# A change to a kernel

A Trainium2 kernel in raw Bass. Each change is traced through the code before it is run; then its result is given, and at the end why.

## The inputs

From the reference program:

~~~python
kernel_name = 'mk_adj_resnorm_d4_adj_r2_248b52'
~~~

The reference program's inputs, by name, type and shape:

~~~text
x: float32 [64, 128, 128]
adj: float32 [128, 128]
L0_gnn_Wg0: float32 [128, 128]
L0_gnn_bg0: float32 [128]
L0_gnn_Wg1: float32 [128, 128]
L0_gnn_bg1: float32 [128]
L0_gnn_Wih: float32 [4, 512, 128]
L0_gnn_Whh: float32 [4, 512, 128]
L0_gnn_bih: float32 [4, 512]
L0_gnn_bhh: float32 [4, 512]
L1_gnn_W1: float32 [256, 128]
L1_gnn_b1: float32 [256]
L1_gnn_g1: float32 [256]
L1_gnn_be1: float32 [256]
L1_gnn_W2: float32 [128, 256]
L1_gnn_b2: float32 [128]
L1_gnn_g2: float32 [128]
L1_gnn_be2: float32 [128]
L2_gnn_W_lin: float32 [128, 128]
L2_gnn_W_val: float32 [128, 128]
L2_gnn_a: float32 [4, 32]
L2_gnn_W_out: float32 [128, 128]
L2_gnn_src: int32 [256]
L2_gnn_dst: int32 [256]
L3_gnn_W1: float32 [128, 256]
L3_gnn_W2: float32 [256, 512]
L3_gnn_W3: float32 [512, 128]
~~~

## The kernel

This version passes the check below. Parts that the changes do not touch are left out, as marked.

~~~python
from contextlib import ExitStack
import concourse.bass as bass
from concourse import mybir
F32 = mybir.dt.float32
F32R = mybir.dt.float32r
I32 = mybir.dt.int32
ALU = mybir.AluOpType
ACT = mybir.ActivationFunctionType
B, T, D = 64, 128, 128
GB = 4
GN = GB * T
NG = B // GB
# ... lines 13 to 21 left out
HI, LO = 0, 1
# ... lines 23 to 27 left out
LATE = dict(QV=(0, 256), L3W1=(256, 512), L3W2=(512, 1536))
# ... lines 29 to 40 left out
def hold(pool, sem, value, passed):
    if not isinstance(value, int) or value > 0:
# ... lines 43 to 55 left out
def live(i, behind):
    return not isinstance(i, int) or 0 <= i - behind < NG
def wait(eng, sem, value):
    if not isinstance(value, int) or value > 0:
        eng.wait_ge(sem, value)
def group4(ap):
    return [ap[:, b * 128:(b + 1) * 128] for b in range(GB)]
def mm3(nc, out, wh, wl, xh, xl, start, stop):
    nc.tensor.matmul(out, wh, xh, start=start, stop=False)
    nc.tensor.matmul(out, wh, xl, start=False, stop=False)
    return nc.tensor.matmul(out, wl, xh, start=False, stop=stop)
def mm_each(nc, out, data, w):
    for o, x in zip(group4(out), group4(data)):
        last = nc.tensor.matmul(o, x, w, start=True, stop=True)
    return last
def take_hi(nc, out, psum, func=ACT.Copy):
    return nc.scalar.activation(out, psum, func)
def take_lo(nc, out, psum, hi, relu=False):
    if relu:
        return nc.vector.scalar_tensor_tensor(out=out, in0=psum, scalar=0.0, in1=f32(hi), op0=ALU.max, op1=ALU.subtract)
    return nc.vector.tensor_tensor(out, psum, f32(hi), ALU.subtract)
class Mem:
    pass
def build(nc, x, xt, adj, gnn_w, lstm_w, whole_w, late_w, vecs, bg0, bg1, src, dst, out):
    with ExitStack() as ctx:
        m = Mem()
        def sb(name, shape, dt=F32):
            return ctx.enter_context(nc.sbuf_tensor(name, shape, dt))
        m.X = sb("X", [128, B, D])
        m.ident = sb("ident", [128, 128])
# ... lines 86 to 91 left out
        m.late = sb("late", [128, 2, LATE_COLS], F32R)
# ... lines 93 to 104 left out
        m.ps = ctx.enter_context(nc.psum_tensor("ps", [128, 8, 512], F32))
        with ExitStack() as hctx:
            m.lstm = hctx.enter_context(nc.sbuf_tensor("lstm", [128, 2, LSTM_COLS], F32R))
            m.H = hctx.enter_context(nc.sbuf_tensor("H", [128, 2, B, T], F32R))
            with ExitStack() as actx:
# ... lines 110 to 113 left out
                m.rowsum4 = actx.enter_context(nc.sbuf_tensor("rowsum4", [128, GN], F32R))
                m.xt = actx.enter_context(nc.sbuf_tensor("xt", [128, 2, GN], F32))
                setup(nc, m, xt, adj, gnn_w, lstm_w, vecs, bg0, bg1, src, dst)
                l0_gnn(nc, m, xt, late_w)
            l0_lstm(nc, m, x, whole_w)
            l0_residual(nc, m)
        with nc.sbuf_tensor("pre1", [128, 2, B, T], F32) as m.pre1, nc.sbuf_tensor("pre2", [128, B, T], F32) as m.pre2:
# ... lines 121 to 123 left out
def setup(nc, m, xt, adj, gnn_w, lstm_w, vecs, bg0, bg1, src, dst):
    with ExitStack() as ctx:
        def sb(name, shape, dt=F32):
            return ctx.enter_context(nc.sbuf_tensor(name, shape, dt))
        def sem(name):
            return ctx.enter_context(nc.semaphore(name))
# ... lines 130 to 160 left out
        ps = m.ps
        with nc.Block() as block:
            @block.sync
            def _(sp):
# ... lines 165 to 169 left out
                for k, ids in enumerate((src, dst)):
                    sp.dma_start(row_i[:, k, :], ids.partition_broadcast(128)).then_inc(loaded, 16)
                    sp.dma_start(col_i[:, k, :], ids.rearrange("(n a) -> n a", a=ET)).then_inc(loaded, 16)
                for g in range(2):
                    sp.dma_start(m.xt[:, g, :], xt[:, g * GN:(g + 1) * GN]).then_inc(x_landed, 16)
# ... lines 175 to 177 left out
            def _(pool):
                chain = Chain(pool, made)
                chain(nc.gpsimd.memset(m.ident[:, :], 0.0))
                chain(nc.gpsimd.affine_select(out=m.ident[:, :], in_=m.ident[:, :], compare_op=ALU.not_equal, fill=1.0,
# ... lines 182 to 198 left out
            def _(v):
# ... lines 200 to 205 left out
                chain(nc.vector.tensor_tensor(m.wg1[:, LO, :], w1, f32(m.wg1[:, HI, :]), ALU.subtract))
                chain(nc.vector.tensor_tensor(m.adj2[:, :], adj_t, adj_t, ALU.mult))
                chain(nc.vector.tensor_copy(m.adj2s[:, HI, :], m.adj2[:, :]))
                chain(nc.vector.tensor_tensor(m.adj2s[:, LO, :], m.adj2[:, :], f32(m.adj2s[:, HI, :]), ALU.subtract))
                chain(nc.vector.tensor_tensor(m.lbias[:, :], m.vec[:, V_BIH:V_BIH + 16], m.vec[:, V_BHH:V_BHH + 16], ALU.add))
                chain(nc.vector.tensor_scalar(m.abd[:, :], m.abd[:, :], m.vec[:, V_A:V_A + 1], None, ALU.mult))
                chain(nc.vector.tensor_tensor(anorm[:, 0, :], adjn[:, :], m.ident[:, :], ALU.add))
                chain(nc.vector.tensor_tensor(anorm[:, 1, :], adj_t, m.ident[:, :], ALU.add))
                chain(nc.vector.reduce_sum(sums[:, 0:1], anorm[:, 0, :], mybir.AxisListType.X))
                chain(nc.vector.reduce_sum(sums[:, 1:2], anorm[:, 1, :], mybir.AxisListType.X))
                chain(nc.vector.tensor_tensor(half[:, :], anorm[:, 0, :], m.ident[:, :], ALU.mult))
                chain(nc.vector.reduce_sum(sums[:, 2:3], half[:, :], mybir.AxisListType.X))
# ... lines 218 to 249 left out
                chain(nc.vector.reduce_sum(edge_adj[:, :], perm[:, :, 0:128], mybir.AxisListType.X))
# ... lines 251 to 258 left out
                chain(nc.vector.tensor_copy(masks[:, 0:1], m.ident[:, 0:1]))
                chain(nc.vector.tensor_tensor(masks[:, 0:1], masks[:, 0:1], m.ident[:, 1:2], ALU.add))
                chain(nc.vector.tensor_tensor(masks[:, 2:3], m.ident[:, 0:1], m.ident[:, 2:3], ALU.add))
                v.wait_ge(pe, 6)
                chain(nc.vector.tensor_copy(rs[:, HI, :], ps[:, 4, 0:128]))
                chain(nc.vector.tensor_tensor(rs[:, LO, :], ps[:, 4, 0:128], f32(rs[:, HI, :]), ALU.subtract))
                chain(nc.vector.tensor_scalar(mix[:, 0, :], f32(rs[:, LO, :]), m.ident[:, 2:3], None, ALU.mult))
# ... lines 266 to 270 left out
                chain(nc.vector.tensor_tensor(bgs[:, LO, :], bg1b[:, :], f32(bgs[:, HI, :]), ALU.subtract))
                chain(nc.vector.tensor_scalar(mix[:, 1, :], f32(bgs[:, LO, :]), m.ident[:, 1:2], None, ALU.mult))
# ... lines 273 to 281 left out
            def _(t_):
# ... lines 283 to 289 left out
                for k in range(2):
                    for t in range(ET):
                        last = nc.tensor.transpose(ps[:, 1, (k * ET + t) * 128:(k * ET + t + 1) * 128],
                                                   onehot[:, k, t * 128:(t + 1) * 128], m.ident[:, :])
# ... lines 294 to 299 left out
                for t in range(ET):
                    last = nc.tensor.matmul(ps[:, 5, t * 128:(t + 1) * 128], bcast[:, 0, t, :], m.ident[:, :], start=True,
# ... lines 302 to 304 left out
                nc.tensor.transpose(ps[:, 3, 0:128], half[:, :], m.ident[:, :]).then_inc(pe, 1)
                nc.tensor.matmul(ps[:, 4, 0:128], ones[:, :], m.gnn[:, GNN["adjT"][0]:GNN["adjT"][1]], start=True,
                                 stop=True).then_inc(pe, 1)
def l0_gnn(nc, m, xt, late_w):
    with ExitStack() as ctx:
        def sb(name, shape, dt=F32):
            return ctx.enter_context(nc.sbuf_tensor(name, shape, dt))
        def sem(name):
            return ctx.enter_context(nc.semaphore(name))
        xw = sb("a_xw", [128, GN])
        h = sb("a_h", [128, GN])
        ah = sb("a_ah", [128, 2, GN], F32R)
# ... lines 317 to 324 left out
        later = m.late[:, :, :].rearrange("p k (g c) -> p k g c", g=NG)
        xtd = xt.rearrange("p (g c) -> p g c", c=GN)
        ps = m.ps
        w0, adj_t = [m.gnn[:, GNN[n][0]:GNN[n][1]] for n in ("Wg0", "adjT")]
        DEPTH = 3
        with nc.Block() as block:
            @block.sync
            def _(sp):
                sp.dma_start(late_raw[:, :, :].rearrange("p g c -> p (g c)"), late_w).then_inc(m.w_landed, 16)
                def slot(i, parity):
                    if not isinstance(i, int) or 2 <= i < NG:
                        sp.wait_ge(prod[0], i - 1)
                        sp.dma_start(m.xt[:, parity, :], xtd[:, i, :]).then_inc(landed[parity], 16)
# ... lines 338 to 341 left out
            def _(pe):
                def slot(i, parity):
                    if live(i, 3):
                        pe.wait_ge(ah_lo, i - 2)
                        wait(pe, H_lo, i - 3)
                        nc.tensor.matmul(ps[:, 3, :], m.biasrow[:, :], m.rowsum4[:, :], start=True, stop=False)
                        mm3(nc, ps[:, 3, :], m.wg1[:, HI, :], m.wg1[:, LO, :], ah[:, HI, :], ah[:, LO, :], False,
# ... lines 349 to 355 left out
                    if live(i, 0):
                        wait(pe, landed[parity], 8 * (i - parity))
                        mm_each(nc, ps[:, 0, :], m.xt[:, parity, :], w0).then_inc(prod[0], 1)
                slots(pe, DEPTH, slot)
            @block.scalar
            def _(act):
                def slot(i, parity):
                    if live(i, 3):
                        act.wait_ge(prod[3], i - 2)
                        take_hi(nc, H[:, HI, i - 3, :], ps[:, 3, :], ACT.Relu).then_inc(H_hi, 1)
                    if live(i, 2):
                        act.wait_ge(prod[2], i - 1)
                        take_hi(nc, ah[:, HI, :], ps[:, 2, :]).then_inc(ah_hi, 1)
# ... lines 369 to 373 left out
            def _(v):
                def slot(i, parity):
                    if live(i, 3):
                        v.wait_ge(H_hi, i - 2)
                        take_lo(nc, H[:, LO, i - 3, :], ps[:, 3, :], H[:, HI, i - 3, :], relu=True).then_inc(H_lo, 1)
                    if live(i, 2):
                        v.wait_ge(ah_hi, i - 1)
                        take_lo(nc, ah[:, LO, :], ps[:, 2, :], ah[:, HI, :]).then_inc(ah_lo, 1)
                    if live(i, 3):
                        if isinstance(i, int) and i == 3:
# ... lines 384 to 386 left out
                    if live(i, 0):
                        wait(v, prod[1], i)
# ... lines 389 to 395 left out
            def _(pool):
                def slot(i, parity):
                    if live(i, 3):
                        hold(pool, w_hi, i - 2, passed)
                        for w, raw in ((lstm, lraw), (later, late_raw)):
                            last = nc.gpsimd.tensor_tensor(w[:, LO, i - 3, :], raw[:, i - 3, :],
# ... lines 402 to 404 left out
def l0_lstm(nc, m, x, whole_w):
    with ExitStack() as ctx:
        def sb(name, shape, dt=F32):
            return ctx.enter_context(nc.sbuf_tensor(name, shape, dt))
# ... lines 409 to 416 left out
        ps = m.ps
        gate_prod, gate_act, cell_done, tanh_done, h_raw, h_hi, h_done, H_done, own, passed = [
            ctx.enter_context(nc.semaphore(f"b_{n}")) for n in ("gate_prod", "gate_act", "cell", "tanh", "h_raw", "h_hi", "h", "H", "own", "passed")]
        class Loop:
            def __init__(self, p, before):
# ... lines 422 to 431 left out
                self.before = before
                self.kept, self.ends = self.steps - 2, 2
                self.step0 = before.step0 + before.steps * before.turns if before else 0
                self.gate0 = before.gate0 + before.per * before.turns if before else 0
                self.kept0 = before.kept0 + before.kept * before.turns if before else 0
                self.end0 = before.end0 + before.ends * before.turns if before else 0
                self.own0 = before.own0 + before.own_at[-1] * before.turns if before else 0
                self.H = m.H[:, :, :, 0:self.nw * p].rearrange("a k (i q b) (w j) -> a k i q b w j", q=2, b=self.nb, j=p)
            def cols(self, ap):
                return ap.rearrange("a (b w) -> a b w", w=self.nw)
            def step(self, i, k):
                return self.steps * i + (self.step0 + k)
            def gate(self, i, k):
                return self.per * i + (self.gate0 + self.ahead[k])
            def own(self, i, k):
                return self.own_at[-1] * i + (self.own0 + self.own_at[k + 1])
            def last(self, i, k):
                if k:
                    return self, i, k - 1
                if isinstance(i, int) and i == 0:
                    return self.before and (self.before, self.before.turns - 1, self.before.steps - 1)
                return self, i - 1, self.steps - 1
        loops = []
        for p in range(1, SKIPS + 1):
            loops.append(Loop(p, loops[-1] if loops else None))
        def all_steps(eng, body):
            for L in loops:
                for k in range(L.steps):
                    body(L, 0, k)
                with eng.Fori(1, L.turns) as i:
                    for k in range(L.steps):
                        body(L, i, k)
        with nc.Block() as block:
            @block.sync
            def _(sp):
                sp.dma_start(m.whole[:, :], whole_w).then_inc(x_landed, 16)
                for k in range(4):
                    c = slice(k * B // 4, (k + 1) * B // 4)
                    sp.dma_start(m.X[:, c, :], x[c].rearrange("b n d -> n b d")).then_inc(x_landed, 16)
                sp.wait_ge(x_landed, 16 * 5)
            @block.gpsimd
            def _(pool):
                def cut(L, i, k):
                    s, q = L.order[k]
                    if s == L.p - 1:
                        hi_, lo_ = [L.H[:, j, i, q, :, :, s] for j in (HI, LO)]
                        hold(pool, h_hi, L.step(i, k) + 1, passed)
                        nc.gpsimd.tensor_tensor(lo_, L.cols(hf[:, q, 0:L.n]), f32(hi_), ALU.subtract).then_inc(H_done, 1)
                all_steps(pool, cut)
            @block.tensor
            def _(pe):
                def step(L, i, k):
                    s, q = L.order[k]
                    first = isinstance(i, int) and k < 2
# ... lines 486 to 493 stand in the diff
                    W = m.lstm[:, :, :].rearrange("a k (p w g c) -> a k p w g c", p=SKIPS, w=2, g=4)
                    xh, xl = [L.H[:, j, i, q, :, :, s] for j in (HI, LO)]
                    for g in L.gates[k]:
                        out_ = L.cols(ps[:, 4 * q + g, 0:L.n])
                        last = mm3(nc, out_, W[:, HI, L.p - 1, 0, g, :], W[:, LO, L.p - 1, 0, g, :], xh, xl, True, s == 0)
# ... lines 499 to 504 stand in the diff
                                hs[:, q, HI, 0:L.n], hs[:, q, LO, 0:L.n], False, True).then_inc(gate_prod, 1)
                all_steps(pe, step)
            @block.scalar
            def _(act):
                def tanh_cell(L, i, k):
                    q = L.order[k][1]
                    act.wait_ge(cell_done, L.step(i, k) + 1)
# ... lines 512 to 522 stand in the diff
                                             ACT.Tanh if g == 2 else ACT.Sigmoid,
                                             bias=m.lbias[:, col:col + 1]).then_inc(gate_act, 1)
                    if k == 0 and L.last(i, k):
                        tanh_cell(*L.last(i, k))
                all_steps(act, step)
                L = loops[-1]
                tanh_cell(L, L.turns - 1, L.steps - 1)
            @block.vector
            def _(v):
                def state(L, i, k):
                    s, q = L.order[k]
                    v.wait_ge(tanh_done, L.step(i, k) + 1)
                    if k < 2:
                        wait(v, H_done, L.ends * i + (L.end0 + k - 1))
                    nc.vector.tensor_tensor(hf[:, q, 0:L.n], gates[:, q, 3, 0:L.n], tanc[:, q, 0:L.n],
                                            ALU.mult).then_inc(h_raw, 1)
                    if s == L.p - 1:
                        hi_, lo_ = [L.H[:, j, i, q, :, :, s] for j in (HI, LO)]
                        new = L.cols(hf[:, q, 0:L.n])
                    else:
                        hi_, lo_ = [hs[:, q, j, 0:L.n] for j in (HI, LO)]
                        new = hf[:, q, 0:L.n]
                    v.wait_ge(h_raw, L.step(i, k) + 1)
                    nc.vector.tensor_copy(hi_, new).then_inc(h_hi, 1)
                    if s < L.p - 1:
                        v.wait_ge(h_hi, L.step(i, k) + 1)
                        nc.vector.tensor_tensor(lo_, new, f32(hi_), ALU.subtract).then_inc(h_done, 1)
                def step(L, i, k):
                    s, q = L.order[k]
                    i_, f_, g_ = [gates[:, q, g, 0:L.n] for g in range(3)]
                    c_ = cell[:, q, 0:L.n]
                    v.wait_ge(gate_act, L.gate(i, k) + 2)
                    if s == 0:
                        nc.vector.tensor_tensor(c_, i_, g_, ALU.mult).then_inc(cell_done, 1)
                    else:
                        nc.vector.tensor_tensor(ig[:, q, 0:L.n], i_, g_, ALU.mult).then_inc(own, 1)
                    if L.last(i, k):
                        state(*L.last(i, k))
                    if s:
                        v.wait_ge(gate_act, L.gate(i, k) + 3)
                        nc.vector.tensor_tensor(fc[:, q, 0:L.n], f_, c_, ALU.mult).then_inc(own, 1)
                        v.wait_ge(own, L.own(i, k))
                        nc.vector.tensor_tensor(c_, ig[:, q, 0:L.n], fc[:, q, 0:L.n], ALU.add).then_inc(cell_done, 1)
                all_steps(v, step)
                L = loops[-1]
                state(L, L.turns - 1, L.steps - 1)
def finish_norm(nc, v, m, stats, ctx, tag, rec):
    chain = Chain(v, ctx.enter_context(nc.semaphore(f"{tag}_gather")))
    S = stats[:, :, :]
# ... lines 572 to 584 left out
def norm_group(nc, m, out, y, g):
    mean = m.mean[:, :].rearrange("p (g b) -> p g b", b=GB)
    rstd = m.rstd[:, :].rearrange("p (g b) -> p g b", b=GB)
    for b, (o, x) in enumerate(zip(group4(out), group4(y))):
        last = nc.vector.tensor_scalar(o, x, mean[:, g, b:b + 1], rstd[:, g, b:b + 1], ALU.subtract, ALU.mult)
    return last
def add_and_count(nc, v, X, ps, stats, g, added, counted):
    nc.vector.tensor_tensor(X[:, g, :], ps, X[:, g, :], ALU.add).then_inc(added, 1)
    v.wait_ge(added, g + 1)
    S = stats[:, :, :].rearrange("p (g b) s -> p g b s", b=GB)
    for b, x in enumerate(group4(X[:, g, :])):
        last = nc.vector.bn_stats(S[:, g, b, :], x)
    last.then_inc(counted, 1)
def l0_residual(nc, m):
    with ExitStack() as ctx:
        hsum = ctx.enter_context(nc.sbuf_tensor("hsum", [128, 2, GN], F32))
        stats = ctx.enter_context(nc.sbuf_tensor("r_stats", [128, B, 6], F32))
        summed, turned, added, counted, rec, root, passed = [
            ctx.enter_context(nc.semaphore(f"r_{n}")) for n in ("sum", "turn", "add", "count", "rec", "root", "passed")]
        H = m.H[:, :, :, :].rearrange("p k (g b) t -> p k g (b t)", b=GB)
        X = m.X[:, :, :].rearrange("p (g b) d -> p g (b d)", b=GB)
        ps = m.ps
        DEPTH = 2
        with nc.Block() as block:
            @block.gpsimd
            def _(pool):
                def slot(i, parity):
                    if live(i, 0):
                        hold(pool, turned, i - 1, passed)
                        nc.gpsimd.tensor_tensor(hsum[:, parity, :], f32(H[:, HI, i, :]), f32(H[:, LO, i, :]),
# ... lines 615 to 617 left out
            def _(pe):
                def slot(i, parity):
                    if live(i, 1):
                        u = (parity + 1) % 2
                        wait(pe, added, i - 2)
                        pe.wait_ge(summed, i)
                        for o, h in zip(group4(ps[:, u, :]), group4(hsum[:, u, :])):
                            last = nc.tensor.transpose(o, h, m.ident[:, :])
                        last.then_inc(turned, 1)
                slots(pe, DEPTH, slot, 4)
            @block.vector
            def _(v):
                def slot(i, parity):
                    if live(i, 2):
                        v.wait_ge(turned, i - 1)
                        add_and_count(nc, v, X, ps[:, parity, :], stats, i - 2, added, counted)
# ... lines 634 to 639 left out
def late(m, name, k, a=0, b=None):
    c0, c1 = LATE[name]
    return m.late[:, k, c0 + a:(c1 if b is None else c0 + b)]
# ... lines 643 to 652 left out
def l1(nc, m):
    with ExitStack() as ctx:
        def sb(name, shape, dt=F32):
            return ctx.enter_context(nc.sbuf_tensor(name, shape, dt))
        def sem(name):
            return ctx.enter_context(nc.semaphore(name))
        xs = sb("c_xs", [128, 2, GN])
        agg = sb("c_agg", [128, 2, GN])
# ... lines 661 to 665 left out
        X = m.X[:, :, :].rearrange("p (g b) d -> p g (b d)", b=GB)
        pre1 = m.pre1[:, :, :, :].rearrange("p k (g b) t -> p k g (b t)", b=GB)
        pre2 = m.pre2[:, :, :].rearrange("p (g b) t -> p g (b t)", b=GB)
        ps = m.ps
        normed, stored, agged, copied, wide, kept, counted = [sem(f"c1_{n}") for n in (
            "normed", "stored", "agged", "copied", "wide", "kept", "counted")]
        rec, root, chs = sem("c1_rec"), sem("c1_root"), sem("c1_chain")
        with nc.Block() as block:
            @block.vector
            def _(v):
                def slot(i, parity):
                    if live(i, 0):
                        wait(v, agged, i - 1)
                        wait(v, stored, i - 1)
                        norm_group(nc, m, xs[:, parity, :], X[:, i, :], i).then_inc(normed, 1)
# ... lines 681 to 692 left out
            def _(act):
                def slot(i, parity):
                    if live(i, 1):
                        wait(act, wide, 2 * (i - 2))
                        act.wait_ge(agged, i)
                        nc.scalar.activation(agg[:, (parity + 1) % 2, :], ps[:, 0, :], ACT.Copy).then_inc(copied, 1)
# ... lines 699 to 703 left out
                    if live(i, 0):
                        act.wait_ge(normed, i + 1)
                        nc.scalar.activation(X[:, i, :], xs[:, parity, :], ACT.Copy).then_inc(stored, 1)
# ... lines 707 to 711 left out
            def _(pe):
                def slot(i, parity):
                    if live(i, 1):
                        pe.wait_ge(normed, i)
                        wait(pe, copied, i - 1)
                        mm_each(nc, ps[:, 0, :], xs[:, (parity + 1) % 2, :], m.ahat[:, :]).then_inc(agged, 1)
                    if live(i, 2):
                        g = i - 2
                        pe.wait_ge(copied, g + 1)
                        wait(pe, kept, 2 * (g - 1))
# ... lines 722 to 725 left out
        hid = sb("c_hid", [128, 2, 2, GN])
        relu, prod, kept2, counted2, rec2, root2, chs2 = [sem(f"c2_{n}") for n in (
            "relu", "prod", "kept", "counted", "rec", "root", "chain")]
        with nc.Block() as block:
            @block.scalar
            def _(act):
                def slot(i, parity):
                    if live(i, 0):
                        wait(act, prod, i - 1)
# ... lines 735 to 755 left out
            def _(pe):
                def slot(i, parity):
                    if live(i, 1):
                        q = (parity + 1) % 2
                        pe.wait_ge(relu, 2 * i)
                        wait(pe, kept2, i - 2)
# ... lines 762 to 766 left out
        z = sb("c_z", [128, 2, GN])
        scaled, turned, added, counted3, rec3, root3 = [sem(f"c3_{n}") for n in (
            "scaled", "turned", "added", "counted", "rec", "root")]
        with nc.Block() as block:
            @block.scalar
            def _(act):
                def slot(i, parity):
                    if live(i, 0):
                        wait(act, turned, i - 1)
                        nc.scalar.activation(z[:, parity, :], pre2[:, i, :], ACT.Identity, bias=coef[:, 1, 2:3],
                                             scale=coef[:, 0, 2:3]).then_inc(scaled, 1)
                slots(act, 1, slot, 4)
                root_norm(nc, act, m, rec3, root3)
            @block.tensor
            def _(pe):
                def slot(i, parity):
                    if live(i, 0):
                        wait(pe, added, i - 1)
                        pe.wait_ge(scaled, i + 1)
                        for o, c in zip(group4(ps[:, parity, :]), group4(z[:, parity, :])):
                            last = nc.tensor.transpose(o, c, m.ident[:, :])
                        last.then_inc(turned, 1)
                slots(pe, 1, slot, 4)
            @block.vector
            def _(v):
                def slot(i, parity):
                    if live(i, 1):
                        v.wait_ge(turned, i)
                        add_and_count(nc, v, X, ps[:, (parity + 1) % 2, :], stats, i - 1, added, counted3)
                slots(v, 1, slot, 4)
                v.wait_ge(counted3, NG)
                finish_norm(nc, v, m, stats, ctx, "c", rec3)
def l2(nc, m):
    with ExitStack() as ctx:
        def sb(name, shape, dt=F32, c=ctx):
            return c.enter_context(nc.sbuf_tensor(name, shape, dt))
        def sem(name):
            return ctx.enter_context(nc.semaphore(name))
        V = sb("V", [128, 2, NG, GB, D], F32R)
        se = sb("se", [128, 2, E])
        pack = sb("d_pack", [GB * HEADS, 2, E])
        attn = sb("attn", [128, ET, NG, GB * HEADS])
        stats = sb("d_stats", [128, B, 6])
        X = m.X[:, :, :].rearrange("p (g b) d -> p g (b d)", b=GB)
        mean = m.mean[:, :].rearrange("p (g b) -> p g b", b=GB)
        rstd = m.rstd[:, :].rearrange("p (g b) -> p g b", b=GB)
        ps = m.ps
        passed = sem("d_passed")
# ... lines 815 to 821 stand in the diff
            centred, normed, copied, turned, thi, tlo, qv, qvhi, qvlo, summed, sloped, leaked, scored, saved, moved0, moved1 = [
                sem(f"d1_{n}") for n in ("centred", "normed", "copied", "turned", "thi", "tlo", "qv", "qvhi", "qvlo",
                                         "summed", "sloped", "leaked", "scored", "saved", "moved0", "moved1")]
            moved = (moved0, moved1)
            qvp = ps[:, 2:4, :].rearrange("p k (b w d) -> p (k b) w d", b=2, w=2)
            sums = ps[:, 4:6, :].rearrange("p k (b e) -> p (k b) e", b=2)
            Q_, V_ = 0, 1
            with nc.Block() as block:
                @block.sync
                def _(sp):
                    for g in range(NG):
                        p0 = g % (NG // 2) * GB * HEADS
                        sp.wait_ge(saved, g + 1)
                        sp.dma_start(se[p0:p0 + GB * HEADS, g // (NG // 2), :], pack[:, g % 2, :]).then_inc(moved[g % 2], 16)
                    for u in range(2):
                        sp.wait_ge(moved[u], 16 * NG // 2)
                @block.gpsimd
                def _(pool):
                    def slot(i, parity):
                        if live(i, 0):
                            hold(pool, turned, i - 1, passed)
                            hold(pool, copied, i - 1, passed)
                            hold(pool, normed, i, passed)
                            nc.gpsimd.tensor_tensor(xc[:, :].rearrange("p (b d) -> p b d", b=GB),
                                                    X[:, i, :].rearrange("p (b d) -> p b d", b=GB),
                                                    mean[:, i, :].unsqueeze(2).broadcast_to([128, GB, D]),
                                                    ALU.subtract).then_inc(centred, 1)
                            hold(pool, centred, i + 1, passed)
                            nc.gpsimd.tensor_tensor(xs[:, parity, :].rearrange("p (b d) -> p b d", b=GB),
                                                    xc[:, :].rearrange("p (b d) -> p b d", b=GB),
                                                    rstd[:, i, :].unsqueeze(2).broadcast_to([128, GB, D]),
                                                    ALU.mult).then_inc(normed, 1)
                    slots(pool, 5, slot)
                @block.tensor
                def _(pe):
                    def slot(i, parity):
                        if live(i, 4):
                            pe.wait_ge(qvlo, 2 * (i - 4) + 2)
                            wait(pe, leaked, i - 4)
                            for b in range(GB):
                                nc.tensor.matmul(sums[:, b, :], q[:, parity, HI, b, :], m.st[:, :], start=True, stop=False)
# ... lines 863 to 881 stand in the diff
                            wait(pe, saved, i - 6)
                            for b in range(GB):
                                last = nc.tensor.matmul(ps[0:GB * HEADS, 6 + u, 0:E], m.score[:, b, :], lz[:, u, b, :],
                                                        start=b == 0, stop=b == GB - 1)
                            last.then_inc(scored, 1)
                    slots(pe, 5, slot)
                @block.scalar
                def _(act):
                    def slot(i, parity):
# ... lines 891 to 905 stand in the diff
                    def slot(i, parity):
                        if live(i, 4):
# ... lines 908 to 920 stand in the diff
                            wait(v, moved[u], 8 * (i - 5 - u))
                            nc.vector.tensor_copy(pack[:, u, :], ps[0:GB * HEADS, 6 + u, 0:E]).then_inc(saved, 1)
                    slots(v, 5, slot)
        with ExitStack() as c2:
            pre = sb("s_pre", [128, 2, E], F32, c2)
            top = sb("s_top", [128, 2, E], F32, c2)
            ex = sb("s_ex", [128, 2, E], F32, c2)
            dv, pe_s, ac = sem("d2_dv"), sem("d2_pe"), sem("d2_ac")
            at_ = attn[:, :, :, :].rearrange("p t g s -> p t (g s)")
            with nc.Block() as block:
                @block.vector
                def _(v):
                    chain = Chain(v, dv)
                    chain(nc.vector.tensor_tensor(se[:, :, :], se[:, :, :], m.loga[:, :].unsqueeze(1).broadcast_to([128, 2, E]),
                                                  ALU.add))
                    for k in range(2):
                        chain(nc.vector.tensor_tensor_scan(pre[:, k, :], m.pen[:, 0:E], se[:, k, :], NEG, ALU.add, ALU.max))
                    for k in range(2):
                        chain(nc.vector.tensor_tensor_scan(top[:, k, ::-1], m.pen[:, E:0:-1], pre[:, k, ::-1], NEG,
                                                           ALU.add, ALU.max))
                    chain(nc.vector.tensor_tensor(se[:, :, :], se[:, :, :], top[:, :, :], ALU.subtract))
                    v.wait_ge(ac, 1)
                    for k in range(2):
                        chain(nc.vector.tensor_tensor_scan(pre[:, k, :], m.same[:, 0:E], ex[:, k, :], 0.0, ALU.mult, ALU.add))
                    for k in range(2):
                        chain(nc.vector.tensor_tensor_scan(top[:, k, ::-1], m.same[:, E:0:-1], pre[:, k, ::-1], 0.0,
                                                           ALU.mult, ALU.max))
                    chain(nc.vector.reciprocal(top[:, :, :], top[:, :, :]))
                    chain(nc.vector.tensor_tensor(ex[:, :, :], ex[:, :, :], top[:, :, :], ALU.mult))
                    v.wait_ge(pe_s, 1)
                    chain(nc.vector.tensor_copy(at_[:, :, :], ps[:, 1, :].rearrange("p (t s) -> p t s", t=ET)))
                @block.tensor
                def _(pe):
                    pe.wait_ge(dv, 12)
                    for t in range(ET):
                        for k in range(2):
                            last = nc.tensor.transpose(ps[:, 1, (t * 2 + k) * 128:(t * 2 + k + 1) * 128],
                                                       ex[:, k, t * 128:(t + 1) * 128], m.ident[:, :])
                    last.then_inc(pe_s, 1)
                @block.scalar
                def _(act):
                    act.wait_ge(dv, 6)
                    nc.scalar.activation(ex[:, :, :], se[:, :, :], ACT.Exp).then_inc(ac, 1)
        with ExitStack() as c3:
            av = sb("e_av", [128, 2, ET, GN], F32, c3)
            y = sb("e_y", [128, GN], F32, c3)
            taken, weighed, summed, copied, out_, added, counted, rec, root = [sem(f"d3_{n}") for n in (
                "taken", "weighed", "summed", "copied", "out", "added", "counted", "rec", "root")]
            with nc.Block() as block:
                @block.tensor
                def _(pe):
                    def slot(i, parity):
                        if live(i, 2):
                            pe.wait_ge(weighed, i - 1)
                            for b, o in enumerate(group4(ps[:, 4, :])):
# ... lines 976 to 979 left out
                        if live(i, 0):
                            wait(pe, weighed, i - 1)
                            for t in range(ET):
# ... lines 983 to 985 left out
                                last = nc.tensor.matmul(o, w, V[:, LO, i, :, :].rearrange("p b d -> p (b d)"),
                                                        start=False, stop=True)
                            last.then_inc(taken, 1)
                        if live(i, 2):
                            pe.wait_ge(copied, i - 1)
                            wait(pe, added, i - 2)
# ... lines 992 to 994 left out
                def _(v):
                    def slot(i, parity):
                        if live(i, 0):
                            v.wait_ge(taken, i + 1)
                            wait(v, summed, i - 1)
# ... lines 1000 to 1005 left out
                        if live(i, 2):
                            v.wait_ge(out_, i - 1)
                            add_and_count(nc, v, X, ps[:, 5, :], stats, i - 2, added, counted)
# ... lines 1009 to 1012 left out
                def _(act):
                    def slot(i, parity):
                        if live(i, 2):
                            act.wait_ge(summed, i - 1)
                            nc.scalar.activation(y[:, :], ps[:, 4, :], ACT.Copy).then_inc(copied, 1)
                    slots(act, 2, slot)
                    root_norm(nc, act, m, rec, root)
def l3(nc, m, out):
    with ExitStack() as ctx:
        def sb(name, shape, dt=F32):
            return ctx.enter_context(nc.sbuf_tensor(name, shape, dt))
        def sem(name):
            return ctx.enter_context(nc.semaphore(name))
        xs = sb("f_xs", [128, GN])
        ax = sb("f_ax", [128, 2, GN], F32R)
        h1 = sb("f_h1", [128, 2, GN])
        a1 = sb("f_a1", [128, 2, 2, GN], F32R)
        h2 = sb("f_h2", [128, 4, GN])
        s3 = sb("f_s3", [128, 2, GN], F32R)
# ... lines 1032 to 1034 left out
        res = sb("f_res", [128, 2, GN])
        X = m.X[:, :, :].rearrange("p (g b) d -> p g (b d)", b=GB)
        S = stats[:, :, :].rearrange("p (g b) s -> p g b s", b=GB)
        outd = out.rearrange("(g b) n d -> n g b d", b=GB)
        ps = m.ps
        normed, copied, last_prod, added, counted, ready, written, passed = [sem(f"f_{n}") for n in (
            "normed", "copied", "last", "added", "counted", "ready", "written", "passed")]
# ... lines 1042 to 1053 left out
        def pair(s, part):
            return [BUF[s][:, k, :] if PARTS[s] == 1 else BUF[s][:, k, part, :] for k in (HI, LO)]
        def count(s, k, g):
            return PARTS[s] * g + k + 1
        def product(s, k):
            o = ps[:, BANK[s][k], :]
            if s == 0:
                last = mm_each(nc, o, xs, m.adj2[:, :])
            elif s == 1:
                for b in range(2):
                    c = slice((2 * k + b) * 128, (2 * k + b + 1) * 128)
                    last = mm3(nc, o[:, b * 256:(b + 1) * 256], ax[:, HI, c], ax[:, LO, c], late(m, "L3W1", HI),
                               late(m, "L3W1", LO), True, True)
            elif s == 2:
                for b, ob in enumerate(group4(o)):
                    c = slice((b % 2) * 256 + k * 128, (b % 2) * 256 + (k + 1) * 128)
                    last = nc.tensor.matmul(ob, h1[:, b // 2, c], m.adj2[:, :], start=True, stop=True)
            elif s == 3:
                for t in range(2):
                    c = 512 * t + 128 * k
                    last = mm3(nc, o, late(m, "L3W2", HI, c, c + 128), late(m, "L3W2", LO, c, c + 128),
                               a1[:, HI, t, :], a1[:, LO, t, :], t == 0, t == 1)
            else:
                for b, ob in enumerate(group4(o)):
# ... lines 1078 to 1083 left out
        with nc.Block() as block:
            @block.tensor
            def _(pe):
                def slot(i, parity):
                    for what in ORDER:
                        if what == NEXT:
                            continue
                        if what == LAST:
                            if live(i, 3):
                                pe.wait_ge(lo[4], i - 2)
                                mm3(nc, ps[:, LAST_BANK, :], m.adj2s[:, HI, :], m.adj2s[:, LO, :], s3[:, HI, :], s3[:, LO, :],
# ... lines 1095 to 1100 left out
                        if s == 0:
                            pe.wait_ge(normed, g + 1)
                        elif k == 0:
                            pe.wait_ge((hi if RELU[s - 1] else lo)[s - 1], count(s - 1, PARTS[s - 1] - 1, g))
                        if (s, k) == (2, 0):
                            wait(pe, added, i - 2)
# ... lines 1107 to 1109 left out
            def _(act):
                def slot(i, parity):
                    for what in ORDER:
                        if what == NEXT and live(i, 0):
                            act.wait_ge(normed, i + 1)
                            nc.scalar.activation(X[:, i, :], xs[:, :], ACT.Copy).then_inc(copied, 1)
# ... lines 1116 to 1121 left out
                        else:
                            take_hi(nc, pair(s, k)[HI], ps[:, BANK[s][k], :]).then_inc(hi[s], 1)
                slots(act, DEPTH, slot)
            @block.vector
            def _(v):
                def slot(i, parity):
                    for what in ORDER:
                        if what == NEXT:
                            if live(i, 4):
                                v.wait_ge(ready, i - 3 + 1)
                                wait(v, stored[parity], stores(i - 6, parity))
                                for b, (o, y) in enumerate(zip(group4(res[:, parity, :]), group4(X[:, i - 4, :]))):
# ... lines 1134 to 1136 left out
                            if live(i, 0):
                                wait(v, prod[0], i)
                                wait(v, copied, i)
                                norm_group(nc, m, xs[:, :], X[:, i, :], i).then_inc(normed, 1)
                        elif what == LAST:
                            if live(i, 3):
                                v.wait_ge(last_prod, i - 2)
                                add_and_count(nc, v, X, ps[:, LAST_BANK, :], stats, i - 3, added, counted)
                        elif live(i, BEHIND[what[0]]) and not RELU[what[0]]:
                            s, k = what
                            v.wait_ge(hi[s], count(s, k, i - BEHIND[s]))
                            h_, l_ = pair(s, k)
                            take_lo(nc, l_, ps[:, BANK[s][k], :], h_).then_inc(lo[s], 1)
# ... lines 1150 to 1184 left out
def kernel(**inputs):
# ... lines 1186 to 1195 left out
    arrays = dict(
        x=a["x"], xt=a["x"].transpose(2, 0, 1).reshape(128, -1), adj=a["adj"],
# ... lines 1198 to 1214 left out
~~~

## The check

Each version is built for the chip and then run in the instruction-level simulator with its race detector on. The run must end, and the outputs must be finite and agree with the reference within bounds. A version can fail by a data race, a semaphore race, a deadlock, NaN or inf, wrong values, a read of memory that it has not written, or a refusal by the build. The simulator fills memory that was never written with NaN and refuses most reads of bytes that still belong to an earlier tile.

## Change 1, to the kernel above

~~~diff
--- before.py
+++ after.py
@@ -486,8 +486,6 @@
                     if L.before and first:
                         P = L.before
                         pe.wait_ge(H_done, P.end0 + (q + 1) * L.nb // P.nb)
-                    elif L.before and isinstance(i, int) and k == 2:
-                        pe.wait_ge(H_done, L.end0)
                     if L.before or not first:
                         M, j, k1 = L.last(i, k)
                         pe.wait_ge(gate_act, M.gate(j, k1))
@@ -499,6 +497,8 @@
                         if s == 0:
                             last.then_inc(gate_prod, 1)
                     if s:
+                        if L.before and isinstance(i, int) and k == 2:
+                            pe.wait_ge(H_done, L.end0)
                         pe.wait_ge(h_done, L.kept * i + (L.kept0 + k - 1))
                         for g in L.gates[k]:
                             mm3(nc, ps[:, 4 * q + g, 0:L.n], W[:, HI, L.p - 1, 1, g, :], W[:, LO, L.p - 1, 1, g, :],
@@ -512,11 +512,11 @@
                     nc.scalar.activation(tanc[:, q, 0:L.n], cell[:, q, 0:L.n], ACT.Tanh).then_inc(tanh_done, 1)
                 def step(L, i, k):
                     q = L.order[k][1]
-                    if L.before or not (isinstance(i, int) and k < 2):
-                        act.wait_ge(h_raw, L.step(i, k - 1))
                     for j, g in enumerate(L.gates[k]):
                         if j == 2 and k and L.last(i, k):
                             tanh_cell(*L.last(i, k))
+                        if g == 3 and (L.before or not (isinstance(i, int) and k < 2)):
+                            act.wait_ge(h_raw, L.step(i, k - 1))
                         act.wait_ge(gate_prod, L.gate(i, k) + j + 1)
                         col = 4 * (L.p - 1) + g
                         nc.scalar.activation(gates[:, q, g, 0:L.n], ps[:, 4 * q + g, 0:L.n],
@@ -815,7 +815,7 @@
         with ExitStack() as c1:
             xc = sb("d_xc", [128, GN], F32, c1)
             xs = sb("d_xs", [128, 2, GN], F32, c1)
-            xt = sb("d_xt", [128, 2, GN], F32R, c1)
+            xt = sb("d_xt", [128, 2, 2, GN], F32R, c1)
             q = sb("d_q", [128, 2, 2, GB, D], F32R, c1)
             z2 = sb("d_z2", [128, GB, E], F32, c1)
             lz = sb("d_lz", [128, 2, GB, E], F32, c1)
@@ -863,19 +863,19 @@
                                 last = nc.tensor.matmul(sums[:, b, :], q[:, parity, LO, b, :], m.st[:, :], start=False,
                                                         stop=True)
                             last.then_inc(summed, 1)
-                        if live(i, 2):
-                            pe.wait_ge(tlo, i - 1)
-                            wait(pe, qvlo, 2 * (i - 2))
-                            for b, (h_, l_) in enumerate(zip(group4(xt[:, HI, :]), group4(xt[:, LO, :]))):
-                                last = mm3(nc, ps[:, 2 + b // 2, (b % 2) * 256:(b % 2) * 256 + 256], h_, l_,
-                                           late(m, "QV", HI), late(m, "QV", LO), True, True)
-                            last.then_inc(qv, 1)
                         if live(i, 1):
                             q_ = (parity + 1) % 2
                             pe.wait_ge(normed, i)
                             for o, c in zip(group4(ps[:, q_, :]), group4(xs[:, q_, :])):
                                 last = nc.tensor.transpose(o, c, m.ident[:, :])
                             last.then_inc(turned, 1)
+                        if live(i, 2):
+                            pe.wait_ge(tlo, i - 1)
+                            wait(pe, qvlo, 2 * (i - 2))
+                            for b, (h_, l_) in enumerate(zip(group4(xt[:, parity, HI, :]), group4(xt[:, parity, LO, :]))):
+                                last = mm3(nc, ps[:, 2 + b // 2, (b % 2) * 256:(b % 2) * 256 + 256], h_, l_,
+                                           late(m, "QV", HI), late(m, "QV", LO), True, True)
+                            last.then_inc(qv, 1)
                         if live(i, 5):
                             u = (parity + 1) % 2
                             pe.wait_ge(leaked, i - 4)
@@ -891,15 +891,17 @@
                         if live(i, 4):
                             act.wait_ge(summed, i - 3)
                             nc.scalar.activation(z2[:, :, :], sums, ACT.Copy, scale=SLOPE).then_inc(sloped, 1)
+                        if live(i, 1):
+                            q_ = (parity + 1) % 2
+                            act.wait_ge(turned, i)
+                            take_hi(nc, xt[:, q_, HI, :], ps[:, q_, :]).then_inc(thi, 1)
                         if live(i, 2):
                             act.wait_ge(qv, i - 1)
                             take_hi(nc, V[:, HI, i - 2, :, :], qvp[:, :, V_, :]).then_inc(qvhi, 1)
                             take_hi(nc, q[:, parity, HI, :, :], qvp[:, :, Q_, :]).then_inc(qvhi, 1)
                         if live(i, 1):
-                            q_ = (parity + 1) % 2
-                            act.wait_ge(turned, i)
-                            take_hi(nc, xt[:, HI, :], ps[:, q_, :]).then_inc(thi, 1)
-                            nc.scalar.activation(X[:, i - 1, :], xs[:, q_, :], ACT.Copy).then_inc(copied, 1)
+                            nc.scalar.activation(X[:, i - 1, :], xs[:, (parity + 1) % 2, :],
+                                                 ACT.Copy).then_inc(copied, 1)
                     slots(act, 5, slot)
                 @block.vector
                 def _(v):
@@ -908,13 +910,14 @@
                             v.wait_ge(sloped, i - 3)
                             wait(v, scored, i - 5)
                             nc.vector.tensor_tensor(lz[:, parity, :, :], sums, z2[:, :, :], ALU.max).then_inc(leaked, 1)
+                        if live(i, 1):
+                            q_ = (parity + 1) % 2
+                            v.wait_ge(thi, i)
+                            take_lo(nc, xt[:, q_, LO, :], ps[:, q_, :], xt[:, q_, HI, :]).then_inc(tlo, 1)
                         if live(i, 2):
                             v.wait_ge(qvhi, 2 * (i - 2) + 2)
                             take_lo(nc, V[:, LO, i - 2, :, :], qvp[:, :, V_, :], V[:, HI, i - 2, :, :]).then_inc(qvlo, 1)
                             take_lo(nc, q[:, parity, LO, :, :], qvp[:, :, Q_, :], q[:, parity, HI, :, :]).then_inc(qvlo, 1)
-                        if live(i, 1):
-                            v.wait_ge(thi, i)
-                            take_lo(nc, xt[:, LO, :], ps[:, (parity + 1) % 2, :], xt[:, HI, :]).then_inc(tlo, 1)
                         if live(i, 5):
                             u = (parity + 1) % 2
                             v.wait_ge(scored, i - 4)
~~~

### Trace

1. The hunks in order:
 - LSTM tensor queue: at `k == 2` of a later loop's first turn, `pe.wait_ge(H_done, L.end0)` moves behind the input matmuls, in front of the `h_done` wait. Touches `H` and PSUM banks `4*q+g`.
 - LSTM scalar queue: the `h_raw` wait moves from the head of the step to gate `g == 3`. Touches `gates`, `tanc`.
 - `l2`: `xt` gains a parity dimension, 4096 to 8192 bytes per partition.
 - `l2` tensor queue: transposes (banks 0/1) move ahead of the QV product (banks 2/3), which reads `xt[:, parity, ...]`.
 - `l2` scalar queue: the `thi` copy moves ahead of the `qvhi` copies; the `copied` copy stays behind them.
 - `l2` vector queue: `tlo` moves ahead of `qvlo`.

2. The `H_done` move. Can the `k == 2` input matmuls read `H` too early? The view `"a k (i q b) (w j)"` makes one (i, q) cover `nb` consecutive batches. `self.kept = self.steps - 2`, `ends = 2` and the `h_done` target `kept0 + k - 1` fit an order with both halves at s=0 first, so k=2 is s=1, q=0. The order's line is left out, but `if k < 2` in `state` agrees with it.
 At k=2 the read is batches 0..nb-1, position 1. At k=0 the queue already waited for `P.end0 + (q + 1) * L.nb // P.nb`, the number of previous-loop ends covering exactly those batches, all positions. k=3 (q=1) is covered by the k=1 wait in the same way.

3. What then needs `L.end0`? The turns i >= 1, whose batches the `H_done` waits at k < 2 do not cover. Every loop with `before` has p >= 2, hence at least four steps, so the k=2 step of turn 0 still executes the wait before `eng.Fori(1, L.turns)`. The new position is under `if s:`, and s=1 there.
 Overwriting banks 0..3 at k=2 is still guarded by `pe.wait_ge(gate_act, M.gate(j, k1))`, which is untouched: with k1=1 it covers the gates of k=0. A later wait cannot introduce a cycle on this queue, as nothing in front of it gained a dependency.

4. The `h_raw` move. The wait `L.step(i, k - 1)` asks that steps through k-2 have formed h. It protected every `gates[:, q, ...]` of the same half. Does anything now protect g = 0, 1, 2?
 Their readers in step k-2 are `i_ * g_` and `f_ * c_`. For s > 0, `cell_done` follows `v.wait_ge(own, L.own(i, k))`, which counts both products; for s = 0, `cell_done` is on `i_ * g_` itself and f is not read.
 The scalar queue performed `tanh_cell` for k-2 during step k-1, at `j == 2`, or at the end when k-1 is 0. That call begins with `act.wait_ge(cell_done, L.step(i, k) + 1)`. It precedes step k in the queue, and ScalarE is strict FIFO, so gates 0..2 are free.

5. Boundaries of that argument. Step 0 of a turn overwrites half 0 last used at step -2; its tanh ran inside the preceding last step, where k is nonzero. Step 1 overwrites half 1 from step -1; its tanh ran at the end of step 0. The same holds across loops through `L.last`. For loop 1's first two steps there is no earlier use, matching the skipped wait. Gate 3 is read only by the h product, and its wait remains immediately before the write.

6. Is `tanc` still safe? `tanh_cell(k-1)` runs inside step k, possibly before the new wait. It overwrites the half read by the h product of k-3. Step k-1 waited at its own g == 3 for `h_raw` through k-3, earlier in the queue. In loop 1, step 1's tanh for step 0 has no prior reader. Closed.

7. Does the new wait deadlock after a tanh wait? In step k it needs `state(k-2)`, issued in vector step k-1. That needs `tanh_done` for k-2, given in scalar step k-1, and two gates of k-1, also given; for a turn's first two steps `state` also waits for an `H_done` of the turn before, which rests on an earlier `h_hi`. The tanh for k-1 in step k needs `cell_done` for k-1, whose gates are likewise complete. For s=0 the vector queue posts `cell_done` before `state`, for s>0 after; neither requires gates of step k. No cycle.

8. Space for `xt`. The c1 buffers become 34816 bytes, given E=256 (from `ps[:, 1, :]` holding ET*2 blocks of 128) and HEADS=4. With V 65536, `se`, `pack`, `attn` 2048 each and stats 1536, `l2` needs 108032. The `l1` stage holds pre1 and pre2, 98304, plus xs/agg 8192, hid 8192 and z 4096: at least 118784 above the same persistent buffers. `l2` cannot sit under pre1/pre2, since 98304 + 103936 + 32768 + 12288 already exceeds 208 KiB before the change. The growth fits.

9. Transposes ahead of QV: item i-1 goes to bank (i-1)%2, last used by item i-3. Formerly slot i waited `tlo` >= i-1 beforehand. Is the lost wait needed? In slot i-1 the QV part waited `tlo` >= (i-1)-1 = i-2, which is item i-3's low half done. At i=3 that is tlo >= 1: item 0. At i=10, tlo >= 8: item 7, the former owner of the bank for item 9. At i=16, tlo >= 14: item 13 against item 15. `tlo` itself follows `thi`, so both readers are done. Items i-2 and i-1 occupy different banks, so ScalarE/VectorE reads of i-2 do not collide.

10. `xt` reuse. `thi` for item i-1 writes `xt[:, q_, HI]`, formerly item i-3. QV of i-3 is in tensor slot i-1, before the transposes of slot i; the Trainium skill's TensorE page says matmuls start and complete in program order, so `turned` >= i implies those reads ended. The vector read of the old HI ended with `tlo` >= i-2, already waited by that queue. LO is written after `v.wait_ge(thi, i)`.
 RAW: QV of i-2 reads `xt[:, parity]`, and item i-2 was written in slot i-1 at `q_ = parity` of slot i. `tlo` >= i-1 covers HI and LO. First trip: slot 1 writes index 0, slot 2 reads index 0. No unwritten read.

11. `q`, `V` and banks 2/3. The high copy to `q[:, parity]` in slot i follows `qv` >= i-1; `sums` of i-4, reading that same parity, is still earlier in tensor slot i. Banks 2/3 are rewritten only after `qvlo` >= 2*(i-2), both low halves through item i-3. `z2`, `lz` and banks 4/5 keep their waits.

12. `copied` lost adjacency to `turned`, but the same queue waits it earlier in the slot under the same `live(i, 1)`. The pool waits `copied` >= i-1 before reusing `xs`, and reads X before `normed`, so the X overwrite is ordered. Inside the moved code `q_` is defined wherever used.

13. Cycles in `l2`: tensor slot i QV needs vector slot i-1 (`tlo`, `qvlo`). Scalar slot i needs transposes then QV, in the order issued. Vector slot i needs `thi` then `qvhi`, also in order. Score needs `leaked` >= i-4 from vector slot i-1. Pool for item i needs slot i-1 events and its own `centred`. All dependencies point backwards or down the same slot.
 Operands: `xt[:, parity, HI, :]` is a two-dimensional F32R slice as before, legal for the matmul, and each product keeps its bank and width.

14. Forecast: no fault found. The riskiest access is ScalarE writing gates 0..2 without the early `h_raw` wait, closed by `act.wait_ge(cell_done, L.step(i, k) + 1)` in the preceding step's tanh; next is the transpose bank reuse, closed by the previous slot's `pe.wait_ge(tlo, i - 1)`. The version should pass.

Verdict before the run: it passes the check (chance of passing: 94 in 100).

### Result

The version passed the check.

## Why change 1 passed

A near version failed with a data race:

~~~text
RaceCondition: Single-core race (core 0)
WRITE(d_xt) without proper synchronization with prior op READ(d_xt) which is DVE instruction #790, but this WRITE is only synchronized with DVE instructions through #789.
Prior Instruction I-5530 : DVE TensorTensor wait:S[d1_thi]>=1 out=[dt.float32r@d_xt_set+512:[[1024, 128], [1, 512]]] in=[dt.float32@ps_set:[[4096, 128], [1, 512]], dt.float32@d_xt_set:[[1024, 128], [1, 512]]] op=AluOpType.subtract  update:S[d1_tlo]++1
Current Instruction I-5414 : ACT Activation wait:S[d1_turned]>=2 out=[dt.float32r@d_xt_set:[[1024, 128], [1, 512]]] in=[dt.float32@ps_set+512:[[4096, 128], [1, 512]], 0, 1, 0] func=ActivationFunctionType.Copy  update:S[d1_thi]++1
~~~

From that version to this one:

~~~diff
--- before.py
+++ after.py
@@ -816,5 +816,5 @@
             xc = sb("d_xc", [128, GN], F32, c1)
             xs = sb("d_xs", [128, 2, GN], F32, c1)
-            xt = sb("d_xt", [128, 2, GN], F32R, c1)
+            xt = sb("d_xt", [128, 2, 2, GN], F32R, c1)
             q = sb("d_q", [128, 2, 2, GB, D], F32R, c1)
             z2 = sb("d_z2", [128, GB, E], F32, c1)
@@ -873,5 +873,5 @@
                             pe.wait_ge(tlo, i - 1)
                             wait(pe, qvlo, 2 * (i - 2))
-                            for b, (h_, l_) in enumerate(zip(group4(xt[:, HI, :]), group4(xt[:, LO, :]))):
+                            for b, (h_, l_) in enumerate(zip(group4(xt[:, parity, HI, :]), group4(xt[:, parity, LO, :]))):
                                 last = mm3(nc, ps[:, 2 + b // 2, (b % 2) * 256:(b % 2) * 256 + 256], h_, l_,
                                            late(m, "QV", HI), late(m, "QV", LO), True, True)
@@ -895,5 +895,5 @@
                             q_ = (parity + 1) % 2
                             act.wait_ge(turned, i)
-                            take_hi(nc, xt[:, HI, :], ps[:, q_, :]).then_inc(thi, 1)
+                            take_hi(nc, xt[:, q_, HI, :], ps[:, q_, :]).then_inc(thi, 1)
                         if live(i, 2):
                             act.wait_ge(qv, i - 1)
@@ -912,6 +912,7 @@
                             nc.vector.tensor_tensor(lz[:, parity, :, :], sums, z2[:, :, :], ALU.max).then_inc(leaked, 1)
                         if live(i, 1):
+                            q_ = (parity + 1) % 2
                             v.wait_ge(thi, i)
-                            take_lo(nc, xt[:, LO, :], ps[:, (parity + 1) % 2, :], xt[:, HI, :]).then_inc(tlo, 1)
+                            take_lo(nc, xt[:, q_, LO, :], ps[:, q_, :], xt[:, q_, HI, :]).then_inc(tlo, 1)
                         if live(i, 2):
                             v.wait_ge(qvhi, 2 * (i - 2) + 2)
~~~

The easiest place to break was `xt` in `l2`. With the transposes ahead of the QV product, the scalar queue writes the high half of item i-1 after waiting only `act.wait_ge(turned, i)`. In slot i the tensor queue has by then waited `tlo` only in slot i-1, for `i - 2`, so item i-2's low half may still be reading its high half. The line that keeps this right is `xt = sb("d_xt", [128, 2, 2, GN], F32R, c1)`, with the indices `q_` for the writers and `parity` for the QV reader: item i-1 then overwrites item i-3, which `tlo` >= i-2 covers.

The near version had one `xt`. Its message shows exactly this: I-5414, the Activation waiting `d1_turned` >= 2, writes `d_xt` while I-5530, the subtract waiting `d1_thi` >= 1, reads the same bytes. That is slot 2: item 1's high half over item 0's. Tensor slot 1 has no QV part, so no `tlo` wait stood before `turned` reached 2. In the kernel before the change, QV with `pe.wait_ge(tlo, i - 1)` stood ahead of the transposes. The rule comes from the message: a write must be ordered after the prior read on another engine.

On a chip. No chip run of this version is shown, and a pass in the simulator leaves that open.

The trace in hindsight. The forecast was right. Step 10 decided it: item i-1 takes the place of item i-3, whose QV reads and low-half read are complete. Step 9's recount holds: i=3 gives `tlo` >= 1, i=10 gives 8, i=16 gives 14. Step 8's sums hold (34816, 108032, 118784), but "given E=256" and "HEADS=4" are inferred, and HEADS=4 rests on no quoted line; the build settles space. Step 2 rests on a left-out order line, as it says. Step 14 ranked the `gates` writes as riskiest and the bank reuse second; it omits `xt`, whose single-buffer form is what the near run broke. The pass settles the LSTM moves for the check in the simulator only.

To carry over. When a producer is moved ahead of the consumer whose wait also guarded a shared buffer, recount what the producer's remaining waits cover for the first trips, and check that the buffer has a second copy indexed alike by writers and readers.
